# A change to a kernel

A Trainium2 kernel in Tile for eight cores. Each change is traced through the code before it is run; then its result is given, and at the end why.

## The inputs

From the reference program:

~~~python
kernel_name = 'mk_hybrid_d1_jaxref_r8_a8eea0'
~~~

The reference program's inputs, by name, type and shape, before any split over the cores:

~~~text
L0_attn_a_x: bfloat16 [1, 2048, 128]
L0_attn_a_Wq: bfloat16 [128, 128]
L0_attn_a_bq: bfloat16 [128]
L0_attn_a_Wk: bfloat16 [128, 8]
L0_attn_a_bk: bfloat16 [8]
L0_attn_a_Wv: bfloat16 [128, 8]
L0_attn_a_bv: bfloat16 [8]
L0_attn_a_Wo: bfloat16 [128, 128]
L0_attn_a_bo: bfloat16 [128]
L0_attn_b_W_toP: bfloat16 [128, 64]
L0_attn_b_W_U: bfloat16 [128, 64, 4]
L0_attn_b_W_F: bfloat16 [128, 64]
L0_attn_b_W_V: bfloat16 [64, 4]
L0_attn_b_W_lam: bfloat16 [64, 64]
L0_attn_b_B_mat: bfloat16 [64, 64]
L0_attn_b_C_mat: bfloat16 [64, 64]
L0_attn_b_W_fromP: bfloat16 [64, 128]
L0_ffn_sim_matrix: bfloat16 [128, 16]
L0_ffn_gates: bfloat16 [16]
L0_ffn_q_proj: bfloat16 [16, 128, 128]
L0_ffn_k_proj: bfloat16 [16, 128, 128]
L0_ffn_v_proj: bfloat16 [16, 128, 128]
L0_ffn_o_proj: bfloat16 [16, 128, 128]
~~~

## The kernel

This version passes the check below. Parts that the changes do not touch are left out, as marked.

~~~python
import numpy as np
import ml_dtypes
import concourse.bass as bass
import concourse.tile as tile
from concourse import mybir
from concourse.kernels.custom_comms.mesh import tile_mesh_allgather_device
F32 = mybir.dt.float32
F32R = mybir.dt.float32r
F16 = mybir.dt.float16
BF = mybir.dt.bfloat16
ALU = mybir.AluOpType
ACTF = mybir.ActivationFunctionType
AX = mybir.AxisListType
GROUPS = [list(range(8))]
T, D, NB = 2048, 128, 16
E = 16
def input_shard_spec():
    return {}
def _tables():
# ... lines 20 to 36 left out
    tri64 = (k % 64 <= q).astype(np.float32)
# ... lines 38 to 50 left out
def bc(ap, shape):
    return ap.to_broadcast(list(shape))
def exact(tc, I, out, tabs):
    nc = tc.nc
    V, S, PE, SP = nc.vector, nc.scalar, nc.tensor, nc.sync
    cf_d, csz_d, mk_d = tabs
    from contextlib import ExitStack
    with ExitStack() as es:
        cp = es.enter_context(tc.sbuf_pool(name="x_const", bufs=1))
        wk = es.enter_context(tc.sbuf_pool(name="x_work", bufs=1))
# ... lines 61 to 77 left out
        SP.dma_start(out=tri[:], in_=mk_d[:, 0, 7, :])
        V.tensor_copy(out=trf[:], in_=tri[:])
# ... lines 80 to 82 left out
        V.tensor_scalar(out=band[:, 15, :], in0=ops[:, 0:128], scalar1=0.5, scalar2=-3.0e38, op0=ALU.is_lt, op1=ALU.mult)
# ... lines 84 to 87 left out
        V.tensor_reduce(out=ind[:], in_=idf[:].rearrange("p (h d) -> p h d", d=8), axis=AX.X, op=ALU.add)
        def sqrt_inv(o, v, bias, scale=1.0):
# ... lines 90 to 108 left out
        def softmax_av(qT, KT, Vv, width, scale, b):
            for j in range(4):
                PE.matmul(ops[:, j * 512:(j + 1) * 512], lhsT=qT, rhs=KT[:, j * 512:(j + 1) * 512], start=True, stop=True)
            P = wk.tile([128, NB, 128], F32, name="x_P")
# ... lines 113 to 134 left out
        def mm(lhsT, rhs, n, rows=128):
# ... lines 136 to 138 left out
        with ExitStack() as st:
# ... lines 140 to 169 left out
            with tc.For_i(0, NB, 1) as b:
                qb = wk.tile([128, 128], F32, name="x_qb")
                V.tensor_copy(out=qb[:].unsqueeze(1), in_=Qa[:, bass.ds(b, 1), :])
                qT = tr(qb[:], "x_qT")
                ob = wk.tile([128, 128], F32, name="x_oa")
                with tc.For_i(0, 16, 1) as h:
                    qh = wk.tile([128, 128], F32, name="x_qh")
                    V.tensor_scalar(out=qh[:], in0=qT[:], scalar1=ind[:, bass.ds(h, 1)], scalar2=None, op0=ALU.mult)
                    o = softmax_av(qh[:], KTa, Va, 8, float(1.0 / np.sqrt(8.0)), b)
                    V.tensor_copy(out=ob[:, bass.ds(h * 8, 8)], in_=o[:, 0:8])
                oT = tr(ob[:], "x_oT")
                y = wk.tile([128, 128], F32, name="x_y")
                V.tensor_tensor(out=y[:], in0=mm(oT[:], W[:, 144:272], 128), in1=bi[:, 144:272], op=ALU.add)
                V.tensor_tensor(out=X[:, bass.ds(b, 1), :], in0=X[:, bass.ds(b, 1), :], in1=y[:].unsqueeze(1), op=ALU.add)
        def ffn():
            with ExitStack() as st:
                fp = st.enter_context(tc.sbuf_pool(name="x_ffn", bufs=1))
                Wf = {}
                for nm in "qkvo":
                    Wf[nm] = fp.tile([128, E, 128], F32, name="x_W" + nm)
                    b_ = wk.tile([128, E, 128], BF, name="xb_p", tag="xb", bufs=2)
                    SP.dma_start(out=b_[:], in_=I["ffn_%s_proj" % nm][:, :, :].rearrange("e c h -> c e h"))
                    V.tensor_copy(out=Wf[nm][:], in_=b_[:])
                simb = fp.tile([128, E], BF, name="x_simb")
                gb = fp.tile([128, E], BF, name="x_gb")
                SP.dma_start(out=simb[:], in_=I["ffn_sim_matrix"][:, :])
                SP.dma_start(out=gb[:], in_=bc(I["ffn_gates"][:].unsqueeze(0), (128, E)))
                simf = fp.tile([128, E], F32, name="x_simf")
                sq = fp.tile([128, E], F32, name="x_sq")
                sg = fp.tile([128, E], F32, name="x_sg")
                ones = fp.tile([128, 128], F32, name="x_ones")
                V.memset(ones[:], 1.0)
                V.tensor_copy(out=simf[:], in_=simb[:])
                V.tensor_tensor(out=sq[:], in0=simf[:], in1=simf[:], op=ALU.mult)
                sqrt_inv(sq[:], mm(ones[:], sq[:], E), c[:, 1:2])
                V.tensor_tensor(out=simf[:], in0=simf[:], in1=sq[:], op=ALU.mult)
                S.activation(out=sg[:], in_=gb[:], func=ACTF.Exp, scale=-1.0)
                V.tensor_scalar(out=sg[:], in0=sg[:], scalar1=1.0, scalar2=None, op0=ALU.add)
# ... lines 208 to 211 left out
                RWf = fp.tile([128, NB, E], F32, name="x_RWf")
                with tc.For_i(0, NB, 1) as b:
# ... lines 214 to 217 left out
                    V.tensor_reduce(out=ri[:, 0:1], in_=xq[:], axis=AX.X, op=ALU.add)
                    sqrt_inv(ri[:, 0:1], ri[:, 0:1], c[:, 1:2])
                    lg = wk.tile([128, E], F32, name="x_lg")
                    V.scalar_tensor_tensor(out=lg[:], in0=mm(xnT[:], simf[:], E), scalar=ri[:, 0:1], in1=sg[:], op0=ALU.mult, op1=ALU.subtract)
# ... lines 222 to 226 left out
                    ex = wk.tile([128, E], F32, name="x_ex")
                    S.activation(out=ex[:], in_=lg[:], func=ACTF.Exp, bias=ri[:, 1:2])
                    tm = wk.tile([128, E], F32, name="x_tm")
# ... lines 230 to 232 left out
                    rw = wk.tile([128, E], F32, name="x_rw")
                    V.scalar_tensor_tensor(out=rw[:], in0=tm[:], scalar=ri[:, 2:3], in1=ex[:], op0=ALU.mult, op1=ALU.add, accum_out=ri[:, 3:4])
                    V.reciprocal(out=ri[:, 3:4], in_=ri[:, 3:4])
                    V.tensor_scalar(out=rw[:], in0=rw[:], scalar1=ri[:, 3:4], scalar2=None, op0=ALU.mult)
                    V.tensor_copy(out=RWf[:, bass.ds(b, 1), :], in_=rw[:].unsqueeze(1))
                    acc = wk.tile([128, 3, 128], F32, name="x_acc")
                    V.memset(acc[:], 0.0)
                    for e in range(E):
                        p = pp.tile([128, 512], F32, name="x_p3", tag="W")
                        for i, nm in enumerate("qkv"):
                            PE.matmul(p[:, i * 128:(i + 1) * 128], lhsT=xnT[:], rhs=Wf[nm][:, e, :], start=True, stop=True)
                        V.scalar_tensor_tensor(out=acc[:].rearrange("p a b -> p (a b)"), in0=p[:, 0:384], scalar=rw[:, e:e + 1],
                                               in1=acc[:].rearrange("p a b -> p (a b)"), op0=ALU.mult, op1=ALU.add)
                    for i, dst in ((0, QTf), (1, KTf)):
                        t = tr(acc[:, i, :], "x_tqk%d" % i)
                        V.tensor_copy(out=dst[:, bass.ds(b * 128, 128)], in_=t[:])
                    V.tensor_copy(out=Vf[:, bass.ds(b, 1), :], in_=acc[:, 2:3, :])
                with tc.For_i(0, NB, 1) as b:
                    qT = wk.tile([128, 128], F32, name="x_qT2")
                    V.tensor_copy(out=qT[:], in_=QTf[:, bass.ds(b * 128, 128)])
                    o = softmax_av(qT[:], KTf, Vf, 128, float(1.0 / np.sqrt(128.0)), b)
                    oT = tr(o[:], "x_oT2")
                    rw = wk.tile([128, 1, E], F32, name="x_rw2")
                    V.tensor_copy(out=rw[:], in_=RWf[:, bass.ds(b, 1), :])
                    y = wk.tile([128, 128], F32, name="x_y2")
                    V.tensor_copy(out=y[:].unsqueeze(1), in_=X[:, bass.ds(b, 1), :])
                    for e in range(E):
                        V.scalar_tensor_tensor(out=y[:], in0=mm(oT[:], Wf["o"][:, e, :], 128), scalar=rw[:, 0, e:e + 1], in1=y[:],
                                               op0=ALU.mult, op1=ALU.add)
                    V.tensor_copy(out=X[:, bass.ds(b, 1), :], in_=y[:].unsqueeze(1))
        ffn()
        with ExitStack() as st:
            sp_ = st.enter_context(tc.sbuf_pool(name="x_ssm", bufs=1))
            def ld(src, shape, name):
                t = sp_.tile(list(shape), F32, name="x_" + name)
                b_ = wk.tile(list(shape), BF, name="xb_" + name, tag="xb", bufs=2)
                SP.dma_start(out=b_[:], in_=src)
                V.tensor_copy(out=t[:], in_=b_[:])
                return t
            Wt = ld(I["attn_b_W_toP"][:, :], (128, 64), "toP")
            WF = ld(I["attn_b_W_F"][:, :], (128, 64), "WF")
            U = ld(I["attn_b_W_U"][:, :, :].rearrange("d p a -> d (p a)"), (128, 256), "U")
            Vv = ld(bc(I["attn_b_W_V"][:, :].flatten().unsqueeze(0), (128, 256)), (128, 256), "WV")
            lamW = ld(I["attn_b_W_lam"][:, :], (64, 64), "lamW")
            Bm = ld(I["attn_b_B_mat"][:, :], (64, 64), "Bm")
            Cm = ld(I["attn_b_C_mat"][:, :], (64, 64), "Cm")
            fP = ld(I["attn_b_W_fromP"][:, :], (64, 128), "fP")
            V.tensor_tensor(out=U[:], in0=U[:], in1=Vv[:], op=ALU.mult)
            us = sp_.tile([128, 64], F32, name="x_us")
            V.tensor_reduce(out=us[:], in_=U[:].rearrange("d (p a) -> d p a", a=4), axis=AX.X, op=ALU.add)
            V.tensor_tensor(out=Wt[:], in0=Wt[:], in1=us[:], op=ALU.add)
            car = sp_.tile([64, 1], F32, name="x_car")
            V.memset(car[:], 0.0)
            def sigm(src, name):
                g = wk.tile([64, 128], F32, name=name)
                V.tensor_scalar(out=g[:], in0=src, scalar1=-80.0, scalar2=None, op0=ALU.max)
                S.activation(out=g[:], in_=g[:], func=ACTF.Exp, scale=-1.0)
                V.tensor_scalar(out=g[:], in0=g[:], scalar1=1.0, scalar2=None, op0=ALU.add)
                V.reciprocal(out=g[:], in_=g[:])
                return g
            with tc.For_i(0, NB, 1) as b:
# ... lines 294 to 299 left out
                V.tensor_tensor_scan(out=s[:], data0=lam[:], data1=mm(Bm[:], t[:], 128, 64), initial=car[:], op0=ALU.mult, op1=ALU.add)
                V.tensor_copy(out=car[:], in_=s[:, 127:128])
                V.tensor_tensor(out=t[:], in0=mm(Cm[:], s[:], 128, 64), in1=t[:], op=ALU.add)
                y = wk.tile([128, 128], F32, name="x_y3")
                V.tensor_tensor(out=y[:], in0=mm(t[:], fP[:], 128), in1=xb[:], op=ALU.add)
                V.tensor_copy(out=X[:, bass.ds(b, 1), :], in_=y[:].unsqueeze(1))
        ffn()
        Xb = cp.tile([128, NB, 128], BF, name="x_Xb")
        V.tensor_copy(out=Xb[:], in_=X[:])
        SP.dma_start(out=out[0, :, :].rearrange("(b p) c -> p b c", p=128), in_=Xb[:])
def kernel(tc, ins, outs):
    nc = tc.nc
    V, S, G, PE, SP = nc.vector, nc.scalar, nc.gpsimd, nc.tensor, nc.sync
    out = outs[0]
    I = {k.replace("L0_", ""): v for k, v in ins.items()}
# ... lines 315 to 320 left out
    gp = tc.sbuf_pool(name="good", bufs=1)
# ... lines 322 to 324 left out
    with es:
        cp = es.enter_context(tc.sbuf_pool(name="const", bufs=1))
        wk = es.enter_context(tc.sbuf_pool(name="work", bufs=2))
        one = es.enter_context(tc.sbuf_pool(name="one", bufs=1))
        msA = es.enter_context(ExitStack())
        msA.enter_context(tc.manual_schedule(engines={mybir.EngineType.SP, mybir.EngineType.DVE, mybir.EngineType.PE, mybir.EngineType.Activation, mybir.EngineType.Pool}))
        xsrc = I["attn_a_x"][0, :, :].rearrange("(b p) c -> p b c", p=128)
# ... lines 332 to 335 left out
        bia = cp.tile([128, 356], BF, name="bia")
        csz = cp.tile([128, 24, 8], F32, name="csz")
        identf_t = cp.tile([128, 128], F32, name="identf")
        S.preload_act_table_set("natural_log_exp_and_others")
        S.dma_start(out=cb[:], in_=cb_d[:, :])
        S.dma_start(out=Wraw[:, 20:148], in_=I["attn_a_Wq"][:, :])
        S.dma_start(out=Wraw[:, 0:8], in_=I["attn_a_Wk"][:, :])
        for i in range(4):
            (SP if i < 3 else S).dma_start(out=x_sb[:, 4 * i:4 * i + 4, :], in_=xsrc[:, 4 * i:4 * i + 4, :])
        SP.dma_start(out=Wraw[:, 12:20], in_=I["attn_a_Wv"][:, :])
        for nm, a, b in (("attn_a_bk", 0, 8), ("attn_a_bv", 12, 20), ("attn_a_bq", 20, 148)):
# ... lines 347 to 352 stand in the diff
        for k in range(2):
            SP.dma_start(out=xo[:, k:k + 1, :], in_=xsrc[:, bass.ds(offs[k], 1), :])
        identf = identf_t[:]
        cenf = cp.tile([128, 128], F32, name="cenf")
        ident = cb[:, 0:128]
# ... lines 358 to 364 stand in the diff
        W64 = cp.tile([64, 64 + 64 + 64 + 128], BF, name="W64")
        hot = cp.tile([128, 16], F32, name="hot")
        lamB = cp.tile([128, 128], BF, name="lamB")
        G.memset(lamB[:], 0.0)
        mask = cp.tile([128, 2, 8, 128], BF, name="mask")
        Wp = {}
        for nm in ("q", "k", "v", "o"):
            Wp[nm] = cp.tile([128, E, 128], BF, name="Wp_" + nm)
        def warmer(pool, tag="warm"):
            w = pool.tile([128, 512], F32, name="warm", tag=tag)
            def run(n):
                for _ in range(n):
                    PE.matmul(w[:], lhsT=ident, rhs=x_sb[:, 0:4, :].rearrange("p a b -> p (a b)"), start=True, stop=True)
            return run
        eps = cp.tile([128, 4], F32, name="eps")
        ones_b = cp.tile([128, 128], BF, name="ones_b")
        ones_f = cp.tile([128, 128], F32, name="ones_f")
        QTOK = cp.tile([128, 16, 64], BF, name="QTOK")
# ... lines 383 to 390 stand in the diff
        V.memset(eps[:, 3:4], 1.0)
        V.memset(ones_b[:], 1.0)
        V.memset(ones_f[:], 1.0)
        V.memset(KZ[:], 0.0)
        V.memset(QTOK[:, :, 48:64], 0.0)
# ... lines 396 to 409 stand in the diff
        for i in range(4):
            xT_ps = pO.tile([128, 1024], BF, name="xT_ps%d" % i, tag="o%d" % i)
            for j in range(4):
                PE.transpose(xT_ps[:, j * 128:(j + 1) * 128], x_sb[:, 4 * i + j, :], ident)
            if i == 2:
                S.copy(out=Wc[:], in_=Wc_ps[:, 0:212])
                S.copy(out=Wcf[:], in_=Wc_ps[:, 0:212])
                G.tensor_tensor(out=Wl[:], in0=Wcf[:], in1=Wc[:], op=ALU.subtract)
            S.copy(out=xT[:, 4 * i:4 * i + 4, :], in_=xT_ps[:, 0:512].rearrange("p (b c) -> p b c", c=128))
            if i == 1:
                pidP = nc.partition_id(engines=[ET.PE])
                wr3 = Wc_ps[:, 148:212].rearrange("p (h d) -> p h d", d=4)
                for dst, src in ((Wc_ps[:, 0:8], Wraw[:, 0:8]), (Wc_ps[:, 8:10], Wraw[:, 2:4]), (Wc_ps[:, 10:12], Wraw[:, 0:2]),
                                 (Wc_ps[:, 12:148], Wraw[:, 12:148]), (wr3[:, :, 0:2], wq3[:, :, 2:4]), (wr3[:, :, 2:4], wq3[:, :, 0:2])):
# ... lines 424 to 428 left out
        rz = cp.tile([128, 24], F32, name="rz")
        V.tensor_tensor(out=d1[:], in0=st[:, :, 1], in1=st[:, :, 4], op=ALU.subtract)
        V.tensor_tensor(out=d2[:], in0=st[:, :, 2], in1=st[:, :, 5], op=ALU.add)
        V.scalar_tensor_tensor(out=d1[:], in0=d1[:], scalar=32.0, in1=d1[:], op0=ALU.mult, op1=ALU.mult)
        V.tensor_tensor(out=d2[:], in0=d2[:], in1=d1[:], op=ALU.add)
# ... lines 434 to 440 stand in the diff
            for z in zs:
                b = 7 - z if z < 8 else z - 8
                PE.matmul(kv3[:, z, 0:20], lhsT=xT[:, b, :], rhs=W[:, 0:20], start=(z == 8 and W is Wc), stop=(W is Wl), skip_group_check=True)
        xTo = cp.tile([128, 2, 128], BF, name="xTo")
        for k in range(2):
            V.tensor_copy(out=xTo[:, k:k + 1, :], in_=xT[:, bass.ds(offs[k], 1), :])
        rso = cp.tile([128, 2], F32, name="rso")
        cso = cp.tile([128, 2, 8], F32, name="cso")
        bq3 = bia[:, 20:148].rearrange("p (h d) -> p h d", d=8)
        br3 = bia[:, 148:212].rearrange("p (h d) -> p h d", d=4)
        for dst, src in ((bia[:, 8:10], bia[:, 2:4]), (bia[:, 10:12], bia[:, 0:2]),
                         (br3[:, :, 0:2], bq3[:, :, 2:4]), (br3[:, :, 2:4], bq3[:, :, 0:2])):
            G.tensor_copy(out=dst, in_=src)
        q_ps = pO.tile([128, 512], F32, name="q_ps", tag="o1")
        for k in range(2):
            PE.matmul(q_ps[:, k * 192:(k + 1) * 192], lhsT=xTo[:, k, :], rhs=Wc[:, 20:212], start=True, stop=False)
# ... lines 457 to 466 stand in the diff
        qt = cp.tile([128, 2, 2, 16, 4], F32, name="qt")
        kr = cp.tile([128, 24, 2, 4], F32, name="kr")
        Vw = cp.tile([128, 17, 34], F32R, name="Vw")
        Vd = cp.tile([128, 2, 34], F32R, name="Vd")
        q0 = qn[:, :, 0:128].rearrange("p k (h d) -> p k h d", d=8)
        qr0 = qn[:, :, 128:192].rearrange("p k (h d) -> p k h d", d=4)
        def qsb(k):
# ... lines 474 to 486 stand in the diff
            V.tensor_copy(out=KZ[:, a:b, c:c + 16].rearrange("p s (r d) -> p s r d", d=8),
                          in_=bc(kv[:, a:b, 0:8].unsqueeze(2), (128, b - a, 2, 8)))
        for a, b, c in zr:
            V.tensor_tensor(out=KZ[:, a:b, c + 16:c + 24], in0=kv[:, a:b, 0:8], in1=KZ[:, a:b, c:c + 8], op=ALU.subtract)
        V.tensor_tensor(out=q0[:, :, :, 0:4], in0=qt[:, 0], in1=qt[:, 1], op=ALU.add)
        for k in range(2):
# ... lines 493 to 503 stand in the diff
        G.tensor_copy(out=Vw[:], in_=VZ[:, bass.ds(7 - pid, 17), :])
# ... lines 505 to 530 stand in the diff
        SP.dma_start(out=WtF[:, 64:128], in_=I["attn_b_W_F"][:, :])
        for k in range(2):
            SP.dma_start(out=lamB[64 * k:64 * k + 64, 64 * k:64 * k + 64], in_=I["attn_b_W_lam"][:, :])
        for k in range(2):
            SP.dma_start(out=hot[64 * k:64 * k + 64, :], in_=bc(cf_d[bass.ds(offs[k], 1), 0:16], (64, 16)))
        SP.dma_start(out=W64[:, 64:128], in_=I["attn_b_B_mat"][:, :])
        SP.dma_start(out=W64[:, 128:192], in_=I["attn_b_C_mat"][:, :])
        SP.dma_start(out=W64[:, 192:320], in_=I["attn_b_W_fromP"][:, :])
        SP.dma_start(out=Wo[:], in_=I["attn_a_Wo"][:, :])
# ... lines 540 to 573 stand in the diff
        WuF = cp.tile([128, 128], F32, name="WuF")
        Wtf = cp.tile([128, 128], F32, name="Wtf")
        WCF = cp.tile([128, 128], F32, name="WCF")
        lamF = cp.tile([128, 128], F32, name="lamF")
        sel = cp.tile([128, 2, 64], F32, name="sel")
        WT = cp.tile([64, 192], F32, name="WT")
        Wof = cp.tile([128, 128], F32, name="Wof")
        xob = cp.tile([128, 2, 128], F32, name="xob")
        identh_t = cp.tile([128, 128], F16, name="identh")
        identh = identh_t[:]
        big = cp.tile([128, 2, 8], F32, name="big")
        G.memset(big[:], 3.0e38)
        rwT = cp.tile([128, 256], BF, name="rwT")
        G.memset(rwT[:], 0.0)
# ... lines 588 to 616 stand in the diff
                V.tensor_copy(out=W64f[:, 64:320], in_=W64[:, 64:320])
                V.tensor_copy(out=lamF[:], in_=lamB[:])
                V.tensor_copy(out=WuF[:, 64:128], in_=WtF[:, 64:128])
# ... lines 620 to 634 stand in the diff
            (S.copy if c % 2 else V.tensor_copy)(out=oS[:, c * 512:(c + 1) * 512], in_=O_t[c][0:34, :])
        LA = cp.tile([128, 34], F32, name="LA")
        lA = LA[:, 0:32].rearrange("p (h k) -> p h k", k=2)
        rl = cp.tile([128, 16, 2], F32, name="rl")
        oM = cp.tile([128, 16, 2, 8], F32, name="oM")
        oN = cp.tile([128, 2, 16, 8], F32, name="oN")
# ... lines 641 to 648 stand in the diff
            hs = slice(8 * i, 8 * i + 8)
            V.reciprocal(out=rl[:, hs], in_=ot4[:, :, :, 16])
# ... lines 651 to 657 stand in the diff
            PE.transpose(oT_ps[:, 0:128], oN[:, k].rearrange("p a b -> p (a b)"), identf)
            S.copy(out=oT[:, k * 128:(k + 1) * 128], in_=oT_ps[:, 0:128])
# ... lines 660 to 666 stand in the diff
        msA.close()
        psA.close()
        ENG = {mybir.EngineType.DVE, mybir.EngineType.PE, mybir.EngineType.Activation}
        def stats(xin, l2):
            s6 = wk.tile([128, 2, 6], F32, name="s6")
# ... lines 672 to 679 left out
            if l2:
                lnw = wk.tile([128, 2], F32, name="lnw")
                riv = wk.tile([128, 2], F32, name="riv")
                S.activation(out=lnw[:], in_=mv[:, :, 1], func=ACTF.Ln, scale=128.0, bias=eps[:, 2:3])
            S.activation(out=lnv[:], in_=mv[:, :, 1], func=ACTF.Ln, bias=eps[:, 0:1])
            if l2:
                S.activation(out=riv[:], in_=lnw[:], func=ACTF.Exp, scale=-0.5)
            S.activation(out=rs[:], in_=lnv[:], func=ACTF.Exp, scale=-0.5)
            return rs, riv, mv
        def ffn(xin, xout, L, M, li, after=None):
            st_ = ExitStack()
            with st_:
                st_.enter_context(tc.manual_schedule(engines=ENG))
                pp = st_.enter_context(tc.psum_pool(name="ffn_ps%d" % li, bufs=1, reuse_waits="tile"))
                warm_up = warmer(pp)
                xrT = wk.tile([128, 256], F32, name="xrT")
                for k in range(2):
                    sl = slice(k * 128, (k + 1) * 128)
                    xr_ps = pp.tile([128, 512], F32, name="xr_ps%d" % k, tag="b%d" % k)
                    PE.transpose(xr_ps[:, 0:128], xin[:, k, :], identf)
                    S.copy(out=xrT[:, sl], in_=xr_ps[:, 0:128])
                warm_up(1)
                lg_ps = pp.tile([128, 512], F32, name="lg_ps", tag="b2")
                for k in range(2):
                    PE.matmul(lg_ps[:, k * 16:(k + 1) * 16], lhsT=xrT[:, k * 128:(k + 1) * 128], rhs=simc[:], start=True, stop=True)
                if li == 1:
                    wt_ps = pp.tile([128, 512], F32, name="wt_ps", tag="rb", bufs=4)
                    PE.transpose(wt_ps[0:64, 0:128], Weff[:], identf)
                    PE.transpose(wt_ps[0:64, 128:192], W64f[:, 128:192], identf[0:64, 0:64])
                warm_up(2 if li == 1 else 6)
                rs, riv, mv = stats(xin, True)
                if li == 1:
                    S.copy(out=WT[:], in_=wt_ps[0:64, 0:192])
                    wf_ps = pp.tile([128, 512], F32, name="wf_ps", tag="rb", bufs=4)
# ... lines 714 to 717 left out
                    warm_up(3)
# ... lines 719 to 729 left out
                for k in range(2):
                    S.activation(out=ex[:, k, :], in_=lg[:, k, :], func=ACTF.Exp, bias=npm[:, k:k + 1])
                if li == 1:
                    S.copy(out=WuF[:, 0:64], in_=wf_ps[:, 0:64])
                    S.copy(out=Wtf[:], in_=wf_ps[:, 64:192])
                    S.copy(out=WCF[:], in_=wf_ps[:, 192:320])
# ... lines 736 to 746 left out
                for k in range(2):
                    V.scalar_tensor_tensor(out=val[:, k, :], in0=tm[:, k, :], scalar=ia[:, k:k + 1], in1=pe_[:, k, :],
                                           op0=ALU.mult, op1=ALU.add, accum_out=sm[:, k:k + 1])
                V.reciprocal(out=sm[:], in_=sm[:])
                rw = wk.tile([128, 2, 16], BF, name="rw")
                V.tensor_tensor(out=rw[:], in0=val[:], in1=bc(sm[:].unsqueeze(2), (128, 2, 16)), op=ALU.mult)
                rt_ps = pp.tile([128, 1024], BF, name="rt_ps", tag="b0")
                for k in range(2):
                    PE.transpose(rt_ps[0:16, k * 128:(k + 1) * 128], rw[:, k, :], ident)
# ... lines 756 to 759 left out
                for k in range(2):
                    G.tensor_scalar(out=xn[:, k, :], in0=xin[:, k, :], scalar1=mv[:, k, 0:1], scalar2=rs[:, k:k + 1], op0=ALU.subtract, op1=ALU.mult)
                for k in range(2):
                    PE.transpose(xt_ps[:, k * 128:(k + 1) * 128], xn[:, k, :], identh)
                S.copy(out=xtb[:], in_=xt_ps[:, 0:256])
                RW = wk.tile([128, E, 256], F16, name="RW", bufs=1)
                xs = wk.tile([128, E, 256], F16, name="xs", bufs=1)
# ... lines 767 to 772 left out
                Kall = wk.tile([128, 8, 256], F16, name="Kall", bufs=1)
                Vall = wk.tile([128, 8, 2, 128], F16, name="Vall", bufs=1)
                rbs = {}
                def spread(g):
                    rb = pp.tile([128, 512], F32, name="rb", tag="rb", bufs=4)
                    for j in range(2):
                        PE.matmul(rb[:, j * 256:(j + 1) * 256], lhsT=bc(ident[:, 2 * g + j:2 * g + j + 1], (128, 128)), rhs=rwT[:],
                                  start=True, stop=True)
                    rbs[g] = rb[:].rearrange("p (a b) -> p a b", b=256)
                def keep(g):
                    S.copy(out=RW[:, 2 * g:2 * g + 2, :], in_=rbs[g])
                def scale(g, direct=False, eng=V):
                    gs = slice(2 * g, 2 * g + 2)
                    eng.tensor_tensor(out=xs[:, gs, :], in0=rbs[g] if direct else RW[:, gs, :],
                                      in1=bc(xtb[:].unsqueeze(1), (128, 2, 256)), op=ALU.mult)
                done = []
                def kproj(g):
                    for e in (2 * g, 2 * g + 1):
                        PE.matmul(k_ps[:, 0:256], lhsT=Wp["k"][:, e, :], rhs=xs[:, e, :], start=not done, stop=len(done) == 15)
                        done.append(e)
# ... lines 793 to 796 left out
                scale(0)
                scale(1, eng=G)
                scale(3, True)
                scale(2)
# ... lines 801 to 807 left out
                scale(6, True)
                scale(7, True)
                scale(4)
                scale(5)
                for g in (3, 2, 1, 6, 7, 4, 5):
                    kproj(g)
                S.copy(out=kst[:], in_=k_ps[:, 0:256])
                tile_mesh_allgather_device(tc, Kall[:], kst[:], "R p f -> S p R f", replica_groups=GROUPS, stream="k")
                for e in range(E):
                    for k in range(2):
                        PE.matmul(v_ps[:, k * 128:(k + 1) * 128], lhsT=xs[:, e, k * 128:(k + 1) * 128], rhs=Wp["v"][:, e, :],
                                  start=(e == 0 and k == 0), stop=(e == E - 1), skip_group_check=True)
                V.tensor_copy(out=vst[:], in_=v_ps[:, 0:256].rearrange("p (a b) -> p a b", b=128))
                for g in (6, 7):
                    S.copy(out=RW[:, 2 * g:2 * g + 2, :], in_=rbs[g])
                tile_mesh_allgather_device(tc, Vall[:], vst[:], "R p b f -> S p R b f", replica_groups=GROUPS, stream="v")
                for e in range(E):
                    PE.matmul(q_ps[:, 0:256], lhsT=Wp["q"][:, e, :], rhs=xs[:, e, :], start=(e == 0), stop=(e == E - 1))
                S.copy(out=qst[:], in_=q_ps[:, 0:256])
            st_ = ExitStack()
            with st_:
                st_.enter_context(tc.manual_schedule(engines=ENG))
                pp = st_.enter_context(tc.psum_pool(name="ffa_ps%d" % li, bufs=1, reuse_waits="tile"))
                PA = wk.tile([128, 8, 256], BF, name="PA", bufs=1)
                PB = wk.tile([128, 8, 128], BF, name="PB", bufs=1)
# ... lines 833 to 897 left out
        with st_:
            st_.enter_context(tc.manual_schedule(engines=ENG))
            pp = st_.enter_context(tc.psum_pool(name="ssm_ps", bufs=1, reuse_waits="tile"))
            rs, _, mv = stats(x2, False)
            xn = wk.tile([128, 2, 128], F32, name="xnb")
            warm_up = warmer(pp)
# ... lines 904 to 981 left out
        SP.dma_start(out=ov[:, 0:8, :], in_=fin[:, :, 0, :])
        S.dma_start(out=ov[:, 8:16, :], in_=hi)
        with tc.psum_pool(name="cnt_ps", bufs=1) as pp:
# ... lines 985 to 993 left out
~~~

## The check

Each version is built for the chip and then run in the instruction-level simulator with its race detector on. The run must end, and the outputs must be finite and agree with the reference within bounds. A version can fail by a data race, a semaphore race, a deadlock, NaN or inf, wrong values, a read of memory that it has not written, or a refusal by the build. The simulator fills memory that was never written with NaN and refuses most reads of bytes that still belong to an earlier tile. Tile gives a tile its slot at its first write; tiles of one tag take their slots in the order in which the code first writes them, while other ready work may be reordered; a deadlock over slots is found when the kernel is built.

## Change 1, to the kernel above

~~~diff
--- before.py
+++ after.py
@@ -347,6 +347,8 @@
             SP.dma_start(out=bia[:, a:b], in_=bc(I[nm][:].unsqueeze(0), (128, b - a)))
         SP.dma_start(out=csz[:], in_=csz_d[:, :, :])
         SP.dma_start(out=identf_t[:], in_=cf_d[:, :])
+        sim = cp.tile([128, E], BF, name="sim")
+        SP.dma_start(out=sim[:], in_=I["ffn_sim_matrix"][:, :])
         ET = mybir.EngineType
         pid = nc.partition_id(engines=[ET.SP, ET.DVE, ET.Pool])
         offs = (pid, 15 - pid)
@@ -358,7 +360,6 @@
         cen = cb[:, 128:256]
         tri64 = cb[:, 256:384]
         Wo = cp.tile([128, 128], BF, name="Wo")
-        sim = cp.tile([128, E], BF, name="sim")
         WU = cp.tile([128, 64, 4], BF, name="WU")
         WV = cp.tile([128, 256], BF, name="WV")
         WtF = cp.tile([128, 128], BF, name="WtF")
@@ -383,8 +384,8 @@
         KZ = cp.tile([128, 25, 64], BF, name="KZ")
         VZ = cp.tile([128, 24, 34], F32R, name="VZ")
         KT = cp.tile([128, 9, 128], BF, name="KT")
-        QT = cp.tile([128, 2048], BF, name="QT")
-        QT2 = cp.tile([128, 2048], BF, name="QT2")
+        KT2 = cp.tile([128, 9, 128], BF, name="KT2")
+        QT = cp.tile([128, 1024], BF, name="QT")
         V.memset(eps[:, 0:1], 1e-5)
         V.memset(eps[:, 1:2], 1e-12)
         V.memset(eps[:, 2:3], 1e-17)
@@ -396,14 +397,13 @@
         G.memset(VZ[:].bitcast(F32), 0.0)
         G.tensor_copy(out=VZ[:, 0:8, 16:17], in_=bc(ones_f[:, 0:1].unsqueeze(1), (128, 8, 1)))
         G.tensor_copy(out=VZ[:, 8:24, 33:34], in_=bc(ones_f[:, 0:1].unsqueeze(1), (128, 16, 1)))
-        G.memset(QT[64:128], 0.0)
         wq3 = Wraw[:, 20:148].rearrange("p (h d) -> p h d", d=8)
         psA = es.enter_context(ExitStack())
-        pS = psA.enter_context(tc.psum_pool(name="pS", bufs=3))
+        pS = psA.enter_context(tc.psum_pool(name="pS", bufs=2))
         pO = psA.enter_context(tc.psum_pool(name="pO", bufs=1))
         xT = cp.tile([128, NB, 128], BF, name="xT")
         st = cp.tile([128, NB, 6], F32, name="st")
-        Wc_ps = pS.tile([128, 512], F32, name="Wc_ps", tag="S")
+        Wc_ps = pS.tile([128, 1024], F32, name="Wc_ps", tag="S")
         Wc = cp.tile([128, 212], BF, name="Wc")
         Wl = cp.tile([128, 212], BF, name="Wl")
         Wcf = cp.tile([128, 212], F32, name="Wcf")
@@ -434,7 +434,7 @@
         S.activation(out=d1[:], in_=d2[:], func=ACTF.Ln, scale=1.0 / 128.0, bias=eps[:, 0:1])
         S.activation(out=rz[:, 8:24], in_=d1[:], func=ACTF.Exp, scale=-0.5)
         S.activation(out=rz[:, 0:8], in_=rev(d1[:, 0:8]), func=ACTF.Exp, scale=-0.5)
-        kv_ps = pS.tile([128, 512], F32, name="kv_ps", tag="S")
+        kv_ps = pS.tile([128, 1024], F32, name="kv_ps", tag="S")
         kv3 = kv_ps[:, 0:480].rearrange("p (b c) -> p b c", c=20)
         first = list(range(8, 20)) + list(range(8))
         for zs, W in ((first, Wc), (first, Wl), (range(20, 24), Wc), (range(20, 24), Wl)):
@@ -457,10 +457,18 @@
             PE.matmul(q_ps[:, k * 192:(k + 1) * 192], lhsT=xTo[:, k, :], rhs=Wl[:, 20:212], start=False, stop=True)
         for k in range(2):
             G.tensor_copy(out=cso[:, k:k + 1, :], in_=csz[:, bass.ds(offs[k] + 8, 1), :])
+        simf = cp.tile([128, E], F32, name="simf")
+        sim2 = cp.tile([128, E], F32, name="sim2")
+        simn = cp.tile([128, E], F32, name="simn")
+        simc = cp.tile([128, E], F32, name="simc")
+        G.tensor_copy(out=simf[:], in_=sim[:])
+        G.tensor_tensor(out=sim2[:], in0=simf[:], in1=simf[:], op=ALU.mult)
         for k in range(2):
             G.tensor_copy(out=rso[:, k:k + 1], in_=rz[:, bass.ds(offs[k] + 8, 1)])
         warm_up = warmer(pO, "o2")
-        warm_up(6)
+        ss_ps = pO.tile([128, 512], F32, name="ss_ps", tag="o3")
+        PE.matmul(ss_ps[:, 0:E], lhsT=ones_f[:], rhs=sim2[:], start=True, stop=True)
+        warm_up(7)
         kv = cp.tile([128, 24, 12], F32, name="kv")
         vz = cp.tile([128, 24, 8], F32, name="vz")
         qn = cp.tile([128, 2, 192], F32, name="qn")
@@ -474,13 +482,15 @@
             V.scalar_tensor_tensor(out=qn[:, k, :], in0=q_ps[:, k * 192:(k + 1) * 192], scalar=rso[:, k:k + 1], in1=bia[:, 20:212], op0=ALU.mult, op1=ALU.add)
         V.tensor_tensor(out=kv[:], in0=kv3[:, :, 0:12], in1=bc(rz[:].unsqueeze(2), (128, 24, 12)), op=ALU.mult)
         S.copy(out=vz[:], in_=kv3[:, :, 12:20])
+        S.activation(out=sim2[:], in_=ss_ps[:, 0:E], func=ACTF.Ln, bias=eps[:, 1:2])
+        S.activation(out=sim2[:], in_=sim2[:], func=ACTF.Exp, scale=-0.5)
+        V.tensor_tensor(out=kv[:], in0=kv[:], in1=bc(bia[:, 0:12].unsqueeze(1), (128, 24, 12)), op=ALU.add)
         qsb(0)
-        V.tensor_tensor(out=kv[:], in0=kv[:], in1=bc(bia[:, 0:12].unsqueeze(1), (128, 24, 12)), op=ALU.add)
-        qsb(1)
         V.tensor_tensor(out=kr[:, :, 0, :], in0=kv[:, :, 0:4], in1=csz[:, :, 0:4], op=ALU.mult)
         V.tensor_tensor(out=kr[:, :, 1, :], in0=kv[:, :, 8:12], in1=csz[:, :, 4:8], op=ALU.mult)
+        qsb(1)
+        V.tensor_tensor(out=kv[:, :, 0:4], in0=kr[:, :, 0, :], in1=kr[:, :, 1, :], op=ALU.add)
         V.tensor_tensor(out=qt[:, 0], in0=q0[:, :, :, 0:4], in1=bc(cso[:, :, 0:4].unsqueeze(2), (128, 2, 16, 4)), op=ALU.mult)
-        V.tensor_tensor(out=kv[:, :, 0:4], in0=kr[:, :, 0, :], in1=kr[:, :, 1, :], op=ALU.add)
         V.tensor_tensor(out=qt[:, 1], in0=qr0, in1=bc(cso[:, :, 4:8].unsqueeze(2), (128, 2, 16, 4)), op=ALU.mult)
         zr = ((0, 8, 0), (8, 24, 24))
         for a, b, c in zr:
@@ -493,11 +503,16 @@
             c = 24 * k
             V.tensor_copy(out=QTOK[:, :, c:c + 8], in_=q0[:, k])
             S.copy(out=QTOK[:, :, c + 16:c + 24], in_=q0[:, k])
+        PE.matmul(ss_ps[:, 64:64 + E], lhsT=cenf[:], rhs=simn[:], start=True, stop=True)
+        V.tensor_copy(out=simc[:], in_=ss_ps[:, 64:64 + E])
+        kx = cp.tile([64, 64], BF, name="kx")
         for k in range(2):
             c = 24 * k
             V.tensor_tensor(out=QTOK[:, :, c + 8:c + 16], in0=q0[:, k], in1=QTOK[:, :, c:c + 8], op=ALU.subtract)
         G.tensor_tensor(out=vz[:], in0=vz[:], in1=bc(rz[:].unsqueeze(2), (128, 24, 8)), op=ALU.mult)
         G.tensor_tensor(out=vz[:], in0=vz[:], in1=bc(bia[:, 12:20].unsqueeze(1), (128, 24, 8)), op=ALU.add)
+        G.tensor_tensor(out=simn[:], in0=simf[:], in1=sim2[:], op=ALU.mult)
+        G.tensor_scalar(out=cenf[:], in0=identf, scalar1=-1.0 / 128.0, scalar2=None, op0=ALU.add)
         for a, b, c in ((0, 8, 0), (8, 24, 17)):
             G.tensor_copy(out=VZ[:, a:b, c:c + 8], in_=vz[:, a:b, :])
             G.tensor_tensor(out=VZ[:, a:b, c + 8:c + 16], in0=vz[:, a:b, :], in1=VZ[:, a:b, c:c + 8].bitcast(F32), op=ALU.subtract)
@@ -505,26 +520,33 @@
         for h in range(2):
             G.tensor_copy(out=Vd[0:64, h, :], in_=Vw[64 * h:64 * h + 64, 0, :])
             G.tensor_copy(out=Vd[64:128, h, :], in_=Vw[64 * h:64 * h + 64, 16, :])
-        kt_ps = [pS.tile([128, 1024], BF, name="kt_ps%d" % i, tag="S") for i in range(2)]
-        kt9_ps = pO.tile([128, 1024], BF, name="kt9_ps", tag="m")
-        kt3 = [t[:, 0:512].rearrange("p (g c) -> p g c", c=128) for t in kt_ps]
+        kt_ps = [pS.tile([128, 1024], F32, name="kt_ps%d" % i, tag="S") for i in range(2)]
+        kt3 = [t[:].bitcast(BF)[:, 0:640].rearrange("p (g c) -> p g c", c=128) for t in kt_ps]
         npid = pidP * (-1)
         for g in range(9):
-            PE.transpose(kt3[g // 4][:, g % 4, :] if g < 8 else kt9_ps[:, 0:128], KZ[:, bass.ds(npid + (7 + 2 * g), 2), :].rearrange("p a b -> p (a b)"), ident)
+            PE.transpose(kt3[0][:, g, :] if g < 4 else kt3[1][:, g - 4, :], KZ[:, bass.ds(npid + (7 + 2 * g), 2), :].rearrange("p a b -> p (a b)"), ident)
         S.copy(out=KT[:, 0:4, :], in_=kt3[0][:, 0:4, :])
-        S.copy(out=KT[:, 4:8, :], in_=kt3[1][:, 0:4, :])
-        warm_up(1)
+        S.copy(out=KT[:, 4:9, :], in_=kt3[1][:, 0:5, :])
         QT3 = QT[:].rearrange("p (n c) -> p n c", c=128)
-        for hf in range(2):
-            qt_ps = pO.tile([128, 1024], BF, name="qt_ps%d" % hf, tag="o%d" % (3 * hf))
-            qt3 = qt_ps[:].rearrange("p (g c) -> p g c", c=128)
-            for g in range(4):
-                PE.transpose(qt3[:, g, :], QTOK[:, 2 * (4 * hf + g):2 * (4 * hf + g) + 2, :].rearrange("p a b -> p (a b)"), ident)
-            for i in range(2):
-                (S.copy if (hf, i) == (1, 0) else V.tensor_copy)(out=QT3[0:64, 8 * i + 4 * hf:8 * i + 4 * hf + 4, :], in_=qt3[64 * i:64 * i + 64, 0:4, :])
+        for c in range(2):
+            qt_ps = pO.tile([128, 1024], BF, name="qt_ps%d" % c, tag="o%d" % c)
+            qt3 = qt_ps[:, 0:512].rearrange("p (g c) -> p g c", c=128)
+            for j in range(4):
+                h = 2 * (4 * c + j)
+                PE.transpose(qt3[:, j, :], QTOK[:, h:h + 2, :].rearrange("p a b -> p (a b)"), ident)
+            V.tensor_copy(out=QT3[:, 4 * c:4 * c + 4, :], in_=qt3[:, 0:4, :])
+        kt2_ps = pO.tile([128, 1024], BF, name="kt2_ps", tag="o3")
+        kt23 = kt2_ps[:].rearrange("p (g c) -> p g c", c=128)
+        for g in range(1, 9):
+            PE.transpose(kt23[:, g - 1, :], KZ[:, bass.ds(npid + (6 + 2 * g), 2), :].rearrange("p a b -> p (a b)"), ident)
+        V.tensor_copy(out=kx[:], in_=KT[0:64, 0, 64:128])
+        V.tensor_copy(out=KT[0:64, 0, 64:128], in_=KT[0:64, 8, 0:64])
+        V.tensor_copy(out=KT[0:64, 8, 0:64], in_=kx[:])
+        V.tensor_copy(out=KT[64:128, 8, :], in_=KT[0:64, 8, :])
+        V.tensor_copy(out=KT2[:, 1:9, :], in_=kt23[:])
+        V.tensor_copy(out=KT2[64:128, 8, :], in_=KT[0:64, 0, :])
         for nm, a, b in (("attn_a_bo", 212, 340), ("ffn_gates", 340, 356)):
             SP.dma_start(out=bia[:, a:b], in_=bc(I[nm][:].unsqueeze(0), (128, b - a)))
-        SP.dma_start(out=sim[:], in_=I["ffn_sim_matrix"][:, :])
         SP.dma_start(out=WU[:], in_=I["attn_b_W_U"][:, :, :])
         SP.dma_start(out=WV[:], in_=bc(I["attn_b_W_V"][:, :].flatten().unsqueeze(0), (128, 256)))
         SP.dma_start(out=WtF[:, 0:64], in_=I["attn_b_W_toP"][:, :])
@@ -540,34 +562,27 @@
         for nm in ("k", "v", "q", "o"):
             SP.dma_start(out=Wp[nm][:], in_=I["ffn_%s_proj" % nm][:, :, :].rearrange("e c h -> c e h"))
         SP.dma_start(out=mask[:], in_=mk_d[:, :, bass.ds(7 - pid, 8), :])
-        V.tensor_copy(out=KT[0:64, 0, 64:128], in_=kt9_ps[0:64, 0:64])
-        V.tensor_copy(out=KT[0:64, 8, 0:64], in_=kt3[0][0:64, 0, 64:128])
-        V.tensor_copy(out=KT[0:64, 8, 64:128], in_=kt9_ps[0:64, 64:128])
-        V.tensor_copy(out=KT[64:128, 8, :], in_=kt9_ps[64:128, 0:128])
         scA = float(1.0 / np.sqrt(np.float32(8.0)))
         O_t = [pO.tile([128, 512], F32, name="O%d" % c, tag="o%d" % c) for c in range(4)]
-        order = [2, 4, 0, 6, 8, 10, 16, 12, 14] + list(range(1, 16, 2))
+        units = [(0, g, c) for g in (1, 2, 0, 3, 4, 5, 6, 7) for c in range(2)] + [(0, 8, 0)] + [(1, g, c) for g in (8, 1, 2, 3, 4, 5, 6, 7) for c in range(2)]
         pend = []
         navs = [0] * 4
         def flush(n):
             while len(pend) > n:
-                P, sl_, c = pend.pop(0)
-                if sl_ == 16:
-                    P3 = P[:].rearrange("p (a b) -> p a b", b=64)
-                    for d in range(2):
-                        cc = 2 * c + d
-                        navs[cc] += 1
-                        PE.matmul(O_t[cc][0:34, :].rearrange("p (a b) -> p a b", b=128)[:, :, 64:128], lhsT=Vd[:, 1, :], rhs=P3[:, 4 * d:4 * d + 4, :],
-                                  start=False, stop=navs[cc] == 17, skip_group_check=True)
-                    continue
-                navs[c] += 1
-                PE.matmul(O_t[c][0:34, :], lhsT=Vw[:, sl_, :] if sl_ else Vd[:, 0, :], rhs=P[:], start=navs[c] == 1, stop=navs[c] == 17,
-                          skip_group_check=True)
+                P, t, g, c = pend.pop(0)
+                for i in range(2):
+                    if (t, g) == (0, 8):
+                        for cc in range(2):
+                            navs[2 * i + cc] += 1
+                            PE.matmul(O_t[2 * i + cc][0:34, :].rearrange("p (a b) -> p a b", b=128)[:, :, 64:128], lhsT=Vd[:, 1, :],
+                                      rhs=P[:, i, :].rearrange("p (a b) -> p a b", b=64)[:, 4 * cc:4 * cc + 4, :],
+                                      start=False, stop=navs[2 * i + cc] == 17, skip_group_check=True)
+                        continue
+                    cc, sl_ = 2 * i + c, 2 * g + i - t
+                    navs[cc] += 1
+                    PE.matmul(O_t[cc][0:34, :], lhsT=Vw[:, sl_, :] if sl_ % 16 else Vd[:, 0, :], rhs=P[:, i, :],
+                              start=navs[cc] == 1, stop=navs[cc] == 17, skip_group_check=True)
         sg = cp.tile([128, E], F32, name="sg")
-        simf = cp.tile([128, E], F32, name="simf")
-        sim2 = cp.tile([128, E], F32, name="sim2")
-        simn = cp.tile([128, E], F32, name="simn")
-        simc = cp.tile([128, E], F32, name="simc")
         Y = cp.tile([128, 64, 4], F32, name="Y")
         Weff = cp.tile([128, 64], F32, name="Weff")
         W64f = cp.tile([64, 320], F32, name="W64f")
@@ -588,29 +603,26 @@
         zz = cp.tile([128, 128], F32, name="zz")
         G.memset(zz[:], 0.0)
         G.tensor_copy(out=sel[:], in_=bc(identf[:, 0:64].unsqueeze(1), (128, 2, 64)))
-        G.tensor_scalar(out=cenf[:], in0=identf, scalar1=-1.0 / 128.0, scalar2=None, op0=ALU.add)
-        for idx, s in enumerate(order):
-            for c in (0, 1) if s == 16 else (0, 1, 2, 3) if s == 15 else (0, 2, 1, 3):
-                s_ps = pS.tile([128, 512], F32, name="s_ps", tag="S")
-                PE.matmul(s_ps[:], lhsT=KT[:, s // 2, :],
-                          rhs=(QT2 if s % 2 else QT)[:, c * 512:(c + 1) * 512] if s != 16 else QT3[:, 8 * c:8 * c + 8, 64:128], start=True, stop=True)
-                P = wk.tile([128, 512], F32R, name="P", bufs=10)
-                S.activation(out=P[:], in_=s_ps[:], func=ACTF.Exp, scale=scA)
-                if s in (0, 16):
-                    w = 64 if s else 128
-                    V.tensor_tensor(out=P[:].rearrange("p (a b) -> p a b", b=w), in0=P[:].bitcast(F32).rearrange("p (a b) -> p a b", b=w),
-                                    in1=bc(tri64[:, 0:w].unsqueeze(1), (128, 512 // w, w)), op=ALU.mult)
-                pend.append((P, s, c))
-                flush(4 if idx in (0, 1, 2, 3, 6) else 3)
-            if idx == 3:
-                V.memset(QT2[0:64, :], 0.0)
-                V.tensor_copy(out=QT2[64:128, :], in_=QT[0:64, :])
-            if idx == 4:
+        for idx, (t, g, c) in enumerate(units):
+            s_ps = pS.tile([128, 1024], F32, name="s_ps", tag="S")
+            for i in range(2):
+                rows = slice(64 * i, 64 * i + 64)
+                PE.matmul(s_ps[:, 512 * i:512 * i + 512], lhsT=(KT2 if t else KT)[rows, g, :],
+                          rhs=QT3[rows, 0:8, 64:128] if (t, g) == (0, 8) else QT[rows, c * 512:(c + 1) * 512], start=True, stop=True)
+            P = wk.tile([128, 2, 512], F32R, name="P", bufs=6)
+            S.activation(out=P[:].rearrange("p a b -> p (a b)"), in_=s_ps[:], func=ACTF.Exp, scale=scA)
+            if g in (0, 8):
+                w = 128 if (t, g) != (0, 8) else 64
+                Pm = P[:, t:t + 1, :] if w == 128 else P[:]
+                Pm = Pm.rearrange("p i (a b) -> p (i a) b", b=w)
+                n = 4 if w == 128 else 16
+                V.tensor_tensor(out=Pm, in0=Pm.bitcast(F32), in1=bc(tri64[:, 0:w].unsqueeze(1), (128, n, w)), op=ALU.mult)
+            pend.append((P, t, g, c))
+            flush(2)
+            if idx == 12:
                 S.activation(out=sg[:], in_=bia[:, 340:356], func=ACTF.Exp, scale=-1.0)
                 V.tensor_scalar(out=sg[:], in0=sg[:], scalar1=1.0, scalar2=None, op0=ALU.add)
                 V.reciprocal(out=sg[:], in_=sg[:])
-                V.tensor_copy(out=simf[:], in_=sim[:])
-                V.tensor_tensor(out=sim2[:], in0=simf[:], in1=simf[:], op=ALU.mult)
                 V.tensor_tensor(out=Y[:], in0=WU[:], in1=WV[:].rearrange("p (a b) -> p a b", b=4), op=ALU.mult)
                 V.tensor_reduce(out=Weff[:], in_=Y[:], axis=AX.X, op=ALU.add)
                 V.tensor_tensor(out=Weff[:], in0=Weff[:], in1=WtF[:, 0:64], op=ALU.add)
@@ -620,15 +632,6 @@
                 V.tensor_copy(out=Wof[:], in_=Wo[:])
                 V.tensor_tensor(out=xob[:], in0=xo[:], in1=bc(bia[:, 212:340].unsqueeze(1), (128, 2, 128)), op=ALU.add)
                 V.tensor_copy(out=identh, in_=ident)
-            if idx == 8:
-                ss_ps = pO.tile([128, 512], F32, name="ss_ps", tag="m")
-                PE.matmul(ss_ps[:, 0:E], lhsT=ones_f[:], rhs=sim2[:], start=True, stop=True)
-                S.activation(out=sim2[:], in_=ss_ps[:, 0:E], func=ACTF.Ln, bias=eps[:, 1:2])
-                S.activation(out=sim2[:], in_=sim2[:], func=ACTF.Exp, scale=-0.5)
-                G.tensor_tensor(out=simn[:], in0=simf[:], in1=sim2[:], op=ALU.mult)
-            if idx == 10:
-                PE.matmul(ss_ps[:, 64:64 + E], lhsT=cenf[:], rhs=simn[:], start=True, stop=True)
-                V.tensor_copy(out=simc[:], in_=ss_ps[:, 64:64 + E])
         flush(0)
         oS = cp.tile([34, 2048], F32, name="oS")
         for c in range(4):
@@ -641,8 +644,8 @@
         oT = cp.tile([128, 256], F32, name="oT")
         oN5 = oN[:].rearrange("p k (g i) d -> p i g k d", i=2)
         for i in range(2):
-            ot_ps = pS.tile([128, 512], F32, name="ot_ps", tag="S")
-            ot3 = ot_ps[:].rearrange("p (h c) -> p h c", c=64)
+            ot_ps = pS.tile([128, 1024], F32, name="ot_ps", tag="S")
+            ot3 = ot_ps[:, 0:512].rearrange("p (h c) -> p h c", c=64)
             for g in range(8):
                 PE.transpose(ot3[:, g, 0:34], oS[:, (8 * i + g) * 128:(8 * i + g + 1) * 128], identf[0:34, 0:34])
             ot4 = ot3[:, :, 0:34].rearrange("p h (k c) -> p h k c", k=2)
@@ -651,7 +654,7 @@
             V.tensor_reduce(out=oM[:, hs], in_=ot4[:, :, :, 0:16].rearrange("p h k (c d) -> p h k d c", c=2), axis=AX.X, op=ALU.add)
             V.tensor_tensor(out=oN5[:, i], in0=oM[:, hs], in1=bc(rl[:, hs].unsqueeze(3), (128, 8, 2, 8)), op=ALU.mult)
             S.copy(out=lA[:, hs], in_=ot4[:, :, :, 16])
-        warm_up = warmer(pO, "m")
+        warm_up = warmer(pO, "o2")
         warm_up(4)
         for k in range(2):
             oT_ps = pO.tile([128, 512], F32, name="oT_ps%d" % k, tag="o%d" % k)
@@ -660,7 +663,7 @@
         warm_up(1)
         x1 = cp.tile([128, 2, 128], F32, name="x1")
         for k in range(2):
-            pr_ps = pO.tile([128, 512], F32, name="pr_ps%d" % k, tag="o%d" % (2 + k))
+            pr_ps = pO.tile([128, 512], F32, name="pr_ps%d" % k, tag="o%d" % k)
             PE.matmul(pr_ps[:, 0:128], lhsT=oT[:, k * 128:(k + 1) * 128], rhs=Wof[:], start=True, stop=True)
             V.tensor_tensor(out=x1[:, k, :], in0=pr_ps[:, 0:128], in1=xob[:, k, :], op=ALU.add)
         warm_up(2)
~~~

### Trace

1. The hunks in order.
 - `sim` and its load move up to the early SP loads; the old declaration goes.
 - `QT` shrinks to [128, 1024], `QT2` goes, and `KT2` [128, 9, 128] comes.
 - The memset of `QT[64:128]` goes. `pS` goes from 3 bufs to 2, with `Wc_ps` and `kv_ps` at [128, 1024] F32.
 - `simf`, `sim2`, `simn`, `simc` are declared early. G computes `simf` and `sim2`, and PE writes `ss_ps` (tag `o3`).
 - Ln and Exp on `sim2` move before `qsb(0)`, and V operations are reordered.
 - A second `ss_ps` matmul, the `simc` copy and `kx` come after the QTOK copies. G's `simn` and `cenf` writes come after the two `vz` operations.
 - The `KT`, `QT`, `KT2` transposes and copies are rewritten, and the late `sim` load and the `kt9_ps` copies go.
 - The attention loop runs on `units` with paired [128, 2, 512] `P`, bufs 6. The old `idx == 8` and `idx == 10` blocks go.
 - `ot_ps` grows, tag `m` becomes `o2`, and `pr_ps` uses `o0`/`o1`.

2. `sim` moves. `SP.dma_start(out=sim[:], ...)` now follows the `identf_t` load, and the first reader is `G.tensor_copy(out=simf[:], in_=sim[:])`, later in the text. The DMA writes it under that name, so this closes.

3. PSUM space. A [128, 1024] F32 tile takes 4096 bytes per partition, two banks. Two `pS` slots make 4 banks, and tags `o0` to `o3` of `pO` make 4 more. The total is 8 of 8. The printed uses of tag `m` are all removed or renamed, so it takes no ninth bank in the printed text.

4. Does `ss_ps` collide with another `o3` tile? `xT_ps3` held `o3`, and S copies it to `xT` before `ss_ps` is written. The next `o3` tile is `kt2_ps`, written after the `simc` copy in the text. `warm` has `o2`, a separate bank. The tile releases order these uses.

5. First statistics matmul. `rhs=sim2[:]` is written by `G.tensor_tensor(out=sim2[:], in0=simf[:], in1=simf[:], op=ALU.mult)` a few lines before. `ones_f` has its memset. S then reads `ss_ps[:, 0:E]` with `bias=eps[:, 1:2]`, which `V.memset(eps[:, 1:2], 1e-12)` filled. `sim2` is then rewritten in place by Exp. The producers all precede their readers.

6. Second statistics matmul: `PE.matmul(ss_ps[:, 64:64 + E], lhsT=cenf[:], rhs=simn[:], start=True, stop=True)`. Who writes `simn` and `cenf` before it?
 - `simn` is declared by `simn = cp.tile([128, E], F32, name="simn")` in the same change. From there to the matmul the text is all printed: the `rso` copies, the warmer, `qsb`, `kv`, `kr`, `qt`, `KZ`, and the QTOK copies. None names `simn` as an output.
 - Its only writer is `G.tensor_tensor(out=simn[:], in0=simf[:], in1=sim2[:], op=ALU.mult)`. That stands after the matmul, after `V.tensor_tensor(out=QTOK[...])` and both `vz` operations.
 - `cenf` is declared near `identf`. Its printed writer is `G.tensor_scalar(out=cenf[:], in0=identf, scalar1=-1.0 / 128.0, ...)`, one line after `simn`'s writer. Lines 424 to 428 are left out and could name `cenf`; they stand before `simn` exists, so they cannot fill `simn`.

7. Can the tracking turn that order round? Dependencies come from the access history as instructions are written. When the matmul is recorded, `simn` has no earlier write, so no read-after-write edge exists. The later G write becomes a write after a read and is made to follow the matmul. `manual_schedule` names PE and Pool among its engines. No reordering on G helps, since the recorded edge points from the read to the write.
 In the old text `simn` was written in the `idx == 8` block and read at `idx == 10`, with `cenf` written before the loop. The move reversed this pair. The matmul therefore reads 128 × 16 fp32 values that no instruction has produced, and this holds on every schedule.

8. What would follow: `V.tensor_copy(out=simc[:], in_=ss_ps[:, 64:64 + E])` takes the result, and `simc` is `rhs` in the router logits of `ffn`. The unwritten operand is met first, at the matmul itself.

9. Transposes of K. `kt3` views 640 bf16, or 1280 bytes, inside one bank. Trips: g = 0 goes to `kt3[0][:, 0]`, g = 4 to `kt3[1][:, 0]`, g = 8 to `kt3[1][:, 4]`; the two copies take 4 and 5 groups. `kt23` takes g - 1 = 0 to 7, 1024 bf16 in one bank. `KT2` group 0 is never written. The `t = 1` units name g = 8, 1, ..., 7, so nothing reads it.

10. The swap. `kx` saves `KT[0:64, 0, 64:128]`, then that block takes `KT[0:64, 8, 0:64]`, which takes `kx`. All three are on V with tracked tiles. `KT[64:128, 8, :]` then copies rows 0 to 63 of group 8. Each source has been written.

11. Q. For c = 0, j = 0 the transposes take heads 0 and 1; for c = 1, j = 3, heads 14 and 15. `QT3` has 8 groups and all 128 partitions are filled, which is why the old memset can go.

12. Attention units. First trip (0, 1, 0): rows 0:64 and 64:128 write columns 0:512 and 512:1024 of `s_ps`, two separate banks, so the two row tiles do not share one. A middle trip (0, 8, 0) has `rhs` of 8 × 64 = 512 columns. Last trip (1, 7, 1): `sl_` = 13 and 14.
 Each `O_t[cc]` counts 8 (t = 0) + 1 + 8 (t = 1) = 17, matching `stop=navs[cc] == 17`. `sl_` = 16 arises at (1, 8), i = 1, and `sl_ % 16` sends it to `Vd[:, 0, :]`; the mask there is `P[:, 1:2, :]`, the same half. With `flush(2)` at most three P tiles are pending against 6 slots.

13. The tail. `oT_ps0`/`oT_ps1` on `o0`/`o1` are copied to `oT` before `pr_ps` takes those tags, and `warm` on `o2` follows the `oS` copy of `O_t[2]`. These close on the tile releases.

14. Weighing. One fault stands, and it is certain: `simn` (and, on the printed lines, `cenf`) is read by PE before its only write in the text. Because the simulator refuses unwritten memory or finds NaN there, the likely first report is a read of never-written memory. A builder that gives slots at the first write might instead stop on the unplaced tile, which is the less likely wording. The forecast is failure by an uninitialised read.

Verdict before the run: it reads memory that it has not written, or goes out of bounds (chance of passing: 3 in 100).

### Result

The version read memory that it had not written, or went out of bounds.

~~~text
concourse.bass_interp.WorkerFailure: Worker process crashed during simulation: 1 (exit code 1), 2 (exit code 1), 3 (exit code 1), 4 (exit code 1), 5 (exit code 1), 6 (exit code 1), 7 (exit code 1), 8 (exit code 1)
Worker 1 raised RuntimeError: Attempt to read data for sbuf tensor cenf_139 (id: 15) accessed memory that's uninitialized
(The other workers' errors are in this exception's `raised`, and on stderr.)
~~~

## Trying a fix

Steps 6 and 7 found this fault. The message names the other operand of the same matmul: `cenf_139` is `lhsT=cenf[:]`, in SBUF, on worker 1, and all 8 workers crashed. A repair must put both G writes, `simn` and `cenf`, before that matmul; moving the matmul with its `simc` copy does so.

~~~diff
--- before.py
+++ after.py
@@ -504,6 +504,4 @@
             V.tensor_copy(out=QTOK[:, :, c:c + 8], in_=q0[:, k])
             S.copy(out=QTOK[:, :, c + 16:c + 24], in_=q0[:, k])
-        PE.matmul(ss_ps[:, 64:64 + E], lhsT=cenf[:], rhs=simn[:], start=True, stop=True)
-        V.tensor_copy(out=simc[:], in_=ss_ps[:, 64:64 + E])
         kx = cp.tile([64, 64], BF, name="kx")
         for k in range(2):
@@ -514,4 +512,6 @@
         G.tensor_tensor(out=simn[:], in0=simf[:], in1=sim2[:], op=ALU.mult)
         G.tensor_scalar(out=cenf[:], in0=identf, scalar1=-1.0 / 128.0, scalar2=None, op0=ALU.add)
+        PE.matmul(ss_ps[:, 64:64 + E], lhsT=cenf[:], rhs=simn[:], start=True, stop=True)
+        V.tensor_copy(out=simc[:], in_=ss_ps[:, 64:64 + E])
         for a, b, c in ((0, 8, 0), (8, 24, 17)):
             G.tensor_copy(out=VZ[:, a:b, c:c + 8], in_=vz[:, a:b, :])
~~~

Both operands now have a recorded write before the matmul, so PE waits for G. G's `simn` waits only for S's Exp, which needs the first statistics matmul, so no cycle forms. The `simc` copy still precedes `kt2_ps` on tag `o3`, and no tile or bank is added. The remaining risk is a second fault in the paired attention or K swap, which the early crash hid; their slots, masks and 17 counts agree on recount. Chance of passing: 88 in 100.

The patched version passed the check.

The pass confirms that both operands are now written before the matmul reads them; the patched version was not run on a chip. The patch cures the fault and gives up no part of the change, though the K transposes now queue on PE behind both Pool writes. Moving those writes up would also do. The forecast's "waits only for S's Exp" is false: `simn` also reads `simf` and stands after the two `vz` operations on Pool.

## Why change 1 failed

Dependencies follow the order in which the code accesses a tile: a write that stands below a read is made to follow it, and the read gets no wait for that write. The rule comes from Tile's access tracking. Before the change, `cenf` was written ahead of the attention loop and `simn` in the `idx == 8` block, both above the matmul at `idx == 10`. A chip would be harmed too (not run): the product would use whatever SBUF held.

The trace in hindsight. The forecast was right. Step 6 decided it, by listing the printed writers of `simn` and `cenf` and finding both below the matmul; step 7 closed the escape by reordering. Both hold. Recounted: 1280 bytes for 640 bf16, 8 PSUM banks, 17 matmuls per `O_t`, and `sl_` 13 and 14 on the last unit all hold.

Step 6 left `cenf` open because of the omitted lines 424 to 428; the message settles that they do not fill it before the read. The hedge in step 14 about an unplaced tile did not come about: the program was built and the simulator refused the read. The trace named no second fault, and the pass of the patched version agrees with steps 9 to 13 as far as the check goes.

To carry over. When a change moves a consumer or any of its producers, on the same engine or on different ones, find the producing write of each operand above the consumer's place in the new code; a write below it is ordered after the read, not before.
